# A change to a kernel

A Trainium2 kernel in Tile. Each change is traced through the code before it is run; then its result is given, and at the end why.

## The inputs

The reference program's inputs, by name, type and shape:

~~~text
x: float32 [2, 128, 64, 64]
L0_conv_embed_w: float32 [128, 128]
L0_conv_embed_b: float32 [128]
L0_conv_outc_w: float32 [128, 128]
L0_conv_outc_b: float32 [128]
L0_conv_ln_g: float32 [2, 128]
L0_conv_ln_b: float32 [2, 128]
L0_conv_in_w: float32 [2, 512, 128]
L0_conv_conv_w: float32 [2, 256, 1, 4]
L0_conv_conv_b: float32 [2, 256]
L0_conv_xproj_w: float32 [2, 40, 256]
L0_conv_dtproj_w: float32 [2, 256, 8]
L0_conv_dtproj_b: float32 [2, 256]
L0_conv_A_log: float32 [2, 256, 16]
L0_conv_ssm_D: float32 [2, 256]
L0_conv_mout_w: float32 [2, 128, 256]
L0_conv_ffn_w1: float32 [2, 512, 128]
L0_conv_ffn_b1: float32 [2, 512]
L0_conv_ffn_w2: float32 [2, 128, 512]
L0_conv_ffn_b2: float32 [2, 128]
L1_conv_Wq: float32 [128, 128, 3, 3]
L1_conv_bq: float32 [128]
L1_conv_Wk: float32 [128, 128, 3, 3]
L1_conv_bk: float32 [128]
L1_conv_Wv: float32 [128, 128, 3, 3]
L1_conv_bv: float32 [128]
L1_conv_Wo: float32 [128, 128, 1, 1]
L1_conv_bo: float32 [128]
L2_conv_wq: float32 [128, 128]
L2_conv_bq: float32 [128]
L2_conv_wk: float32 [128, 128]
L2_conv_bk: float32 [128]
L2_conv_wv: float32 [128, 128]
L2_conv_bv: float32 [128]
L2_conv_gamma: float32 [1]
L3_conv_conv_w: float32 [4, 128, 128, 3, 3]
L3_conv_conv_b: float32 [4, 128]
L3_conv_attn_in_w: float32 [384, 128]
L3_conv_attn_in_b: float32 [384]
L3_conv_attn_out_w: float32 [128, 128]
L3_conv_attn_out_b: float32 [128]
L3_conv_ln_g: float32 [128]
L3_conv_ln_b: float32 [128]
L3_conv_fus_w: float32 [128, 512]
L3_conv_fus_b: float32 [128]
~~~

## The kernel

This version passes the check below. Parts that the changes do not touch are left out, as marked.

~~~python
from contextlib import ExitStack
import concourse.bass as bass
from concourse import mybir
from concourse._compat import with_exitstack
F32 = mybir.dt.float32
AF = mybir.ActivationFunctionType
ALU = mybir.AluOpType
AX = mybir.AxisListType
PSUM = bass.MemoryType.PSUM
ACT = mybir.EngineType.Activation
B, C, H, W = 2, 128, 64, 64
N = H * W
P = 128
CH = 512
NCH = N // CH
RPC = CH // W
NL = 2
DS = 16
DI = 2 * C
NJ = DI // P
R = (C + 15) // 16
NX = R + 2 * DS
KC = 4
NH = 8
HD = C // NH
SCALES = (1, 2, 4, 8)
NS = len(SCALES)
LN_EPS = 1e-5
EXP_LN_SET = "natural_log_exp_and_others"
K_ID, K_CM, K_HS, K_VS, K_ONE = 0, 128, 256, 512, 528
NK = 656
_VEC = [("embed_b", 1), ("outc_b", 1)]
# ... lines 33 to 41 left out
VEC, NV = {}, 0
# ... lines 43 to 46 left out
NWL = 1872
WL_Z, WL_XP, WL_MO, WL_W1, WL_W2 = (i - DI for i in (WL_IN + DI, WL_XP, WL_MO, WL_W1, WL_W2))
WS_O, WS_Q, WS_K, WS_V, WS_IN, WS_OUT, WS_FUS = 0, 128, 256, 384, 512, 896, 1024
NWA = WS_IN
WS_IN, WS_OUT, WS_FUS = (i - NWA for i in (WS_IN, WS_OUT, WS_FUS))
NWS = 1536
@with_exitstack
def tile_conv_seq(ctx: ExitStack, tc, x, consts, vecs, wemb, wlay, wconv, wdt, wqkv, wsmall, wms, out):
    nc = tc.nc
    kp = ctx.enter_context(tc.tile_pool(name="const", bufs=1))
    kc = kp.tile([P, NK], F32, name="kc")
    vec = kp.tile([P, NV], F32, name="vec")
    xt = kp.tile([P, B, H + 2, W + 2], F32, name="xt")
    nc.sync.dma_start(kc, consts)
    nc.sync.dma_start(vec, vecs)
    def xv(b, c):
        return xt[:, b, 1 + c * RPC : 1 + (c + 1) * RPC, 1 : W + 1]
    def rows(ap):
        return ap.rearrange("p (h w) -> p h w", w=W)
    for b in range(B):
        nc.gpsimd.memset(xt[:, b, 0, :], 0.0)
        nc.gpsimd.memset(xt[:, b, H + 1, :], 0.0)
        nc.gpsimd.memset(xt[:, b, 1 : H + 1, 0:1], 0.0)
        nc.gpsimd.memset(xt[:, b, 1 : H + 1, W + 1 : W + 2], 0.0)
    def load_x(b, c):
        nc.sync.dma_start(xv(b, c), x[b, :, c * RPC : (c + 1) * RPC, :])
    ud = ctx.enter_context(tc.tile_pool(name="ufold", bufs=1, space=bass.MemoryType.DRAM))
    ufold = [ud.tile([P, 18, C], F32, name=f"ufold{k}") for k in range(3)]
    dkept = [ud.tile([P, 6, 18 * 16], F32, name=f"dkept{k}") for k in range(4)]
# ... lines 76 to 78 left out
    def v1(name, i=0):
        return vec[:, VEC[name] + i : VEC[name] + i + 1]
    def pick(row, k, m=P):
        return ident[:k, row : row + 1].to_broadcast([k, m])
    layers, scans = ctx.enter_context(ExitStack()), ctx.enter_context(ExitStack())
    with tc.manual_schedule(), ExitStack() as s:
        wp = layers.enter_context(tc.tile_pool(name="l0w", bufs=1))
        spl = layers.enter_context(tc.tile_pool(name="l0t", bufs=1))
        mm = layers.enter_context(tc.tile_pool(name="l0mm", bufs=2, space=PSUM))
        yp = layers.enter_context(tc.tile_pool(name="l0y", bufs=1, space=PSUM))
        sp = scans.enter_context(tc.tile_pool(name="l0s", bufs=1, side="right"))
        bc = scans.enter_context(tc.tile_pool(name="l0bc", bufs=1, space=PSUM, side="right"))
        dap = scans.enter_context(tc.tile_pool(name="l0da", bufs=4, space=PSUM, side="right"))
        dp = s.enter_context(tc.tile_pool(name="l0d", bufs=2, space=bass.MemoryType.DRAM))
        we = wp.tile([P, 2, C], F32, name="we")
        nc.sync.dma_start(we, wemb)
        sel = wp.tile([P, 32], F32, name="sel")
        nc.vector.tensor_reduce(sel, ident.rearrange("p (q m) -> p m q", q=4), AX.X, ALU.add)
        fsel = wp.tile([P, 4, 4, 32], F32, name="fsel")
        for g in range(4):
            nc.vector.tensor_copy(fsel[:, g], ident[:, 32 * g : 32 * g + 32].unsqueeze(1).to_broadcast([P, 4, 32]))
        def four(g):
            return fsel[:, g].rearrange("p q d -> p (q d)")
# ... lines 102 to 104 left out
        def load_layer(l):
            cw = sp.tile([P, KC + 1, DI], F32, name="cw", tag="h", bufs=5)
            nc.sync.dma_start(cw[:, KC, :], wlay[l][:, :DI])
            nc.sync.dma_start(cw[:, :KC, :].rearrange("p k d -> p (k d)"), wconv[l : l + 1, :].to_broadcast([P, KC * DI]))
            cws.append(cw)
            w = wp.tile([P, NWL - DI], F32, name=f"wl{l}")
            nc.sync.dma_start(w, wlay[l][:, DI:])
            d = wp.tile([R, DI], F32, name=f"wd{l}")
            nc.sync.dma_start(d, wdt[l])
            wl.append(w), wd.append(d)
        def prepare(l):
            an = wp.tile([P, NJ * DS], F32, name=f"an{l}")
            nc.scalar.activation(an, vec[:, VEC[f"A_log{l}"] : VEC[f"A_log{l}"] + NJ * DS], AF.Exp)
            nc.vector.tensor_scalar(an, an, -1.0, None, ALU.mult)
            a = wp.tile([P, NJ, 4, 4], F32, name=f"am{l}")
            for g in range(4):
                pa = mm.tile([P, NJ, DS], F32, name="pa", tag="mm")
# ... lines 122 to 125 left out
            u, cw = wp.tile([P, KC, DI], F32, name=f"wu{l}"), cws[l]
# ... lines 127 to 130 left out
        def load_rest():
            for which in range(3):
                raw = sp.tile([P, 3, 3, C], F32, name="raw", tag="h", bufs=5)
                nc.sync.dma_start(raw.rearrange("p y x c -> p (y x) c"), wqkv[:, which])
                raws.append(raw)
            for c in range(NCH):
                load_x(1, c)
# ... lines 138 to 143 left out
        def fold(which):
            g = [raws[which][:, :, k, :] for k in range(3)]
            lo, hi = (sp.tile([P, 3, 3, C], F32, name=n, tag="h", bufs=5) for n in ("ulo", "uhi"))
# ... lines 147 to 160 left out
        NI, NST, NSL = len(items), 8, 32
        st = [{} for _ in items]
        carries = {}
        prev_xn = [None]
        def has(i):
            return 0 <= i < NI
        def vl(name, i, k=0):
            return v1(f"{name}{items[i][1]}", k)
        def tv(i):
            b, _, c = items[i]
            return xv(b, c)
        def mmt(name, p=P):
            return mm.tile([p, CH], F32, name=name, tag="mm")
        def embed(i):
            if items[i][1] == 0:
                st[i]["pe"] = mmt("pe")
                nc.tensor.matmul(st[i]["pe"], lhsT=we[:, 0, :], rhs=tv(i), start=True, stop=True)
        def embed_out(i):
            if items[i][1] == 0:
                nc.scalar.activation(tv(i), rows(st[i].pop("pe")), AF.Identity, bias=v1("embed_b"))
        def ln_centre(w, k, i):
            pc = w["pc", k] = mmt("pc")
            nc.tensor.matmul(pc, lhsT=cm, rhs=tv(i), start=True, stop=True)
        def ln_square(w, k, i):
            if "sq" not in w:
                w["sq"] = spl.tile([P, 2, CH], F32, name="sq", tag="sq")
                w["cen"] = spl.tile([P, 2, CH], F32, name="cen", tag="cen")
            pc = w.pop(("pc", k))
            nc.scalar.activation(w["sq"][:, k, :], pc, AF.Square)
            nc.scalar.copy(w["cen"][:, k, :], pc)
        def ln_var(w, n):
            var = w["var"] = mmt("var", 2)
            for k in range(n):
                at = K_VS + 8 - k
                nc.tensor.matmul(var[:n], lhsT=kc[:, at : at + n], rhs=w["sq"][:, k, :], start=(k == 0), stop=(k == n - 1))
        def ln_eps(w, n):
            w["ve"] = spl.tile([2, CH], F32, name="ve", tag="ve")
            nc.scalar.activation(w["ve"][:n], w.pop("var")[:n], AF.Identity, bias=eps[:n])
        def ln_rs(w, n):
            w["rs"] = spl.tile([2, CH], F32, name="rs", tag="rs")
            nc.scalar.activation(w["rs"][:n], w["ve"][:n], AF.Ln)
            nc.scalar.activation(w["rs"][:n], w["rs"][:n], AF.Exp, scale=-0.5)
            w["nt"] = spl.tile([2, CH], F32, name="nt", tag="nt")
            nc.scalar.activation(w["nt"][:n], w["rs"][:n], AF.Square)
        def ln_newton(w, n):
            nt = w["nt"][:n]
            nc.gpsimd.tensor_tensor(nt, nt, w["ve"][:n], ALU.mult)
            nc.scalar.activation(nt, nt, AF.Identity, bias=c15[:n], scale=-0.5)
        def ln_step(w, n):
            rs = w["rs"][:n]
            nc.gpsimd.tensor_tensor(rs, rs, w["nt"][:n], ALU.mult)
        def ln_spread(w, k, n):
            w["pr", k] = mmt("pr")
            nc.tensor.matmul(w["pr", k], lhsT=pick(k, n), rhs=w["rs"][:n], start=True, stop=True)
        def ln_scale(w, k, i):
            cen = w["cen"][:, k, :]
            nc.vector.scalar_tensor_tensor(cen, cen, vl("ln_g", i), w.pop(("pr", k)), ALU.mult, ALU.mult)
        def ln_shift(w, k, i, second):
            if second:
                dst = st[i]["x2"] = spl.tile([P, CH], F32, name="x2", tag="x2")
            else:
                xn = st[i]["xn"] = sp.tile([P, KC - 1 + CH], F32, name="xn", tag="xn", bufs=2)
                if items[i][2] == 0:
                    nc.gpsimd.memset(xn[:, : KC - 1], 0.0)
                else:
                    nc.gpsimd.tensor_copy(xn[:, : KC - 1], prev_xn[0][:, CH : CH + KC - 1])
                prev_xn[0] = xn
                dst = xn[:, KC - 1 :]
            nc.scalar.activation(dst, w["cen"][:, k, :], AF.Identity, bias=vl("ln_b", i))
        def pu_taps(i, j, ks):
            w = st[i]
            if ks[0] == 0:
                if j == 0:
                    w["u"] = sp.tile([P, NJ, CH], F32, name="u", tag="u", bufs=3)
                w["pu"] = mmt("pu")
            for k in ks:
                nc.tensor.matmul(
                    w["pu"], lhsT=wu[items[i][1]][:, k, j * P : (j + 1) * P], rhs=w["xn"][:, k : k + CH],
                    start=(k == 0), stop=(k == KC - 1),
                )
        def pu_out(i, j):
            nc.scalar.activation(st[i]["u"][:, j, :], st[i].pop("pu"), AF.Identity, bias=vl("conv_b", i, j))
        def pz_mm(i, j):
            if j == 0:
                st[i]["z"] = spl.tile([P, NJ, CH], F32, name="z", tag="z", bufs=2)
            at = WL_Z + j * P
            st[i]["pz"] = mmt("pz")
            nc.tensor.matmul(st[i]["pz"], lhsT=wl[items[i][1]][:, at : at + P], rhs=st[i]["xn"][:, KC - 1 :], start=True, stop=True)
        def pz_out(i, j):
            nc.scalar.copy(st[i]["z"][:, j, :], st[i].pop("pz"))
        def silu(i, n):
            for o in [st[k][key] for k, key in ((n, "u"), (i, "z")) if has(k)]:
                nc.scalar.activation(o, o, AF.Silu)
            nc.scalar.preload_act_table_set(EXP_LN_SET)
        def xproj(i):
            w = st[i]
            pd = w["pd"] = mmt("pd", NX)
            for j in range(NJ):
                at = WL_XP + j * NX
                nc.tensor.matmul(pd, lhsT=wl[items[i][1]][:, at : at + NX], rhs=w["u"][:, j, :], start=(j == 0), stop=(j == NJ - 1))
        def xproj_out(i):
            st[i]["dbl"] = sp.tile([NX, CH], F32, name="dbl", tag="dbl")
            nc.scalar.copy(st[i]["dbl"], st[i].pop("pd"))
        def spread_bc(i, k):
            if k == 0:
                st[i]["dr"] = dp.tile([2 * DS, CH], F32, name="dr", tag="dr")
                nc.sync.dma_start(st[i]["dr"], st[i]["dbl"][R:])
            dr = st[i]["dr"]
            o = st[i]["bc", k] = sp.tile([P, 4, CH], F32, name=("bb", "cb")[k], tag=("bb", "cb")[k], bufs=2)
            for q in range(4):
                src = dr[k * DS + 4 * q : k * DS + 4 * q + 4, :].rearrange("(o m) f -> o (m f)", o=1)
                nc.sync.dma_start(o[32 * q : 32 * q + 32].rearrange("p m f -> p (m f)"), src.to_broadcast([32, 4 * CH]))
        def dtproj(i, j):
            st[i]["pt", j] = mmt("pt")
            nc.tensor.matmul(st[i]["pt", j], lhsT=wd[items[i][1]][:, j * P : (j + 1) * P], rhs=st[i]["dbl"][:R], start=True, stop=True)
        def soft_plus(i):
            w = st[i]
            w["dt"] = sp.tile([P, NJ, CH], F32, name="dt", tag="dt", bufs=2)
            for j in range(NJ):
                nc.scalar.activation(w["dt"][:, j, :], w.pop(("pt", j)), AF.Softplus, bias=vl("dt_b", i, j))
            nc.scalar.preload_act_table_set(EXP_LN_SET)
        def dt_end(i):
            w = st[i]
            w["dtu"] = sp.tile([P, NJ, CH], F32, name="dtu", tag="dtu", bufs=2)
            nc.gpsimd.tensor_tensor(w["dtu"], w["dt"], w["u"], ALU.mult)
        def spread_dt(g):
            i, s_ = divmod(g, NST)
            o = st[i]["dtb", s_] = sp.tile([P, CH], F32, name="dtb", tag="dtb", bufs=4)
            k = 32 * (s_ % 4)
            for q in range(4):
                nc.sync.dma_start(o[32 * q : 32 * q + 32, :], st[i]["dt"][k : k + 32, s_ // 4, :])
        def spread_dtu(g):
            i, s_ = divmod(g, NST)
            pdu = st[i]["pdu", s_] = bc.tile([P, CH], F32, name="pdu", tag="bc")
            nc.tensor.matmul(pdu, lhsT=four(s_ % 4), rhs=st[i]["dtu"][:, s_ // 4, :], start=True, stop=True)
        def times_b(g):
            i, s_ = divmod(g, NST)
            h = st[i]["h", s_] = sp.tile([P, 4, CH], F32, name="h", tag="h", bufs=5)
            pdu = st[i].pop(("pdu", s_))
            nc.vector.tensor_tensor(h, st[i]["bc", 0], pdu.unsqueeze(1).to_broadcast([P, 4, CH]), ALU.mult)
        def decay(t):
            g, m = divmod(t, 4)
            i, s_ = divmod(g, NST)
            j, gg = divmod(s_, 4)
            da = st[i]["da", s_, m] = dap.tile([P, CH], F32, name="da", tag="da")
            nc.scalar.activation(da, st[i]["dtb", s_], AF.Exp, scale=am[items[i][1]][:, j, gg, m : m + 1])
        def scan(t):
# ... lines 308 to 311 left out
            if (b, l) not in carries:
                carries[b, l] = sp.tile([P, NJ, 4, 4], F32, name="carry", tag="carry", bufs=2)
                nc.gpsimd.memset(carries[b, l], 0.0)
            h, da = st[i]["h", s_], st[i].pop(("da", s_, m))
            nc.vector.tensor_tensor_scan(h[:, m, :], da, h[:, m, :], carries[b, l][:, j, gg, m : m + 1], ALU.mult, ALU.add)
            if m == 3:
                nc.gpsimd.tensor_copy(carries[b, l][:, j, gg, :].unsqueeze(2), h[:, :, CH - 1 : CH])
                nc.gpsimd.tensor_tensor(h, h, st[i]["bc", 1], ALU.mult)
        def y_pair(g):
            i, s_ = divmod(g, NST)
            j, gg = divmod(s_, 4)
            if gg == 0:
                st[i]["py", j] = yp.tile([P, CH], F32, name="py", tag="y")
# ... lines 325 to 332 left out
        def y_out(i, j):
            u = st[i]["u"][:, j, :]
            nc.vector.scalar_tensor_tensor(u, u, vl("ssm_D", i, j), st[i].pop(("py", j)), ALU.mult, ALU.add)
        def gate(i):
            nc.gpsimd.tensor_tensor(st[i]["z"], st[i]["z"], st[i]["u"], ALU.mult)
        def mix_out(i):
            po = st[i]["po"] = mmt("po")
            for j in range(NJ):
                at = WL_MO + j * P
                nc.tensor.matmul(po, lhsT=wl[items[i][1]][:, at : at + P], rhs=st[i]["z"][:, j, :], start=(j == 0), stop=False)
            nc.tensor.matmul(po, lhsT=ident, rhs=tv(i), start=False, stop=True)
        def mix_add(i):
            nc.scalar.copy(tv(i), rows(st[i].pop("po")))
        def ffn_up(i, f):
            w = st[i]
            if f == 0:
                if i == NI - 1:
                    w["hid"] = spa.tile([P, 4, CH], F32, name="hid", tag="sc", bufs=3)
                else:
                    w["hid"] = sp.tile([P, 4, CH], F32, name="hid", tag="h", bufs=5)
            ph = mmt("ph")
            at = WL_W1 + f * P
            nc.tensor.matmul(ph, lhsT=wl[items[i][1]][:, at : at + P], rhs=w["x2"], start=True, stop=True)
            nc.scalar.activation(w["hid"][:, f, :], ph, AF.Identity, bias=vl("ffn_b1", i, f))
        def gelu(i):
            nc.scalar.activation(st[i]["hid"], st[i]["hid"], AF.Gelu)
            nc.scalar.preload_act_table_set(EXP_LN_SET)
        def ffn_down(i, fs):
            if fs[0] == 0:
                st[i]["pf"] = mmt("pf")
            for f in fs:
                at = WL_W2 + f * P
                nc.tensor.matmul(st[i]["pf"], lhsT=wl[items[i][1]][:, at : at + P], rhs=st[i]["hid"][:, f, :], start=(f == 0), stop=False)
            if fs[-1] == 3:
                nc.tensor.matmul(st[i]["pf"], lhsT=ident, rhs=tv(i), start=False, stop=True)
        def ffn_add(i):
            b, l, c = items[i]
            if l == NL - 1:
                xr = st[i]["xr"] = spl.tile([P, CH], F32, name="xr", tag="xr")
                nc.sync.dma_start(xr, x[b, :, c * RPC : (c + 1) * RPC, :].rearrange("c h w -> c (h w)"))
            nc.scalar.activation(tv(i), rows(st[i].pop("pf")), AF.Identity, bias=vl("ffn_b2", i))
        def out_mm(i):
            if items[i][1] == NL - 1:
                st[i]["po"] = mmt("po2")
                nc.tensor.matmul(st[i]["po"], lhsT=we[:, 1, :], rhs=tv(i), start=True, stop=False)
                nc.tensor.matmul(st[i]["po"], lhsT=ident, rhs=st[i].pop("xr"), start=False, stop=True)
        def out_add(i):
            if items[i][1] == NL - 1:
                nc.scalar.activation(tv(i), rows(st[i].pop("po")), AF.Identity, bias=v1("outc_b"))
            st[i].clear()
        def background(i):
            todo = [[] for _ in range(NSL)]
            def at(t, f, *a):
                todo[t].append((f, a))
# ... lines 387 to 391 left out
            if has(p):
                at(7, y_out, p, 1), at(7, gate, p)
                at(9, mix_out, p), at(11, mix_add, p)
            if has(n):
                at(0, pu_taps, n, 0, (0, 1)), at(1, pu_taps, n, 0, (2, 3)), at(2, pu_out, n, 0)
# ... lines 397 to 426 left out
        eps = wp.tile([P, 1], F32, name="eps")
        nc.gpsimd.memset(eps, LN_EPS)
        c15 = wp.tile([P, 1], F32, name="c15")
        nc.gpsimd.memset(c15, 1.5)
        NG, NT = NI * NST, NI * NSL
        def slot(i, todo, t_):
# ... lines 433 to 446 left out
            for f, a in todo[t_]:
                f(*a)
        for i in range(-2, NI):
            todo = background(i)
            for t_ in range(NSL):
                slot(i, todo, t_)
        todo = background(NI)
        for t_ in range(8):
            slot(NI, todo, t_)
        scans.close()
        wbig = ctx.enter_context(tc.tile_pool(name="wbig", bufs=1, side="right", reuse_waits="tile"))
        wa = wbig.tile([P, NWA], F32, name="wa")
        uw = wbig.tile([P, NS, 9, C], F32, name="uw", tag="wbig")
        nc.sync.dma_start(wa, wsmall[:, :NWA])
        QG = 256
        NB, NTH = P // 32, N // P // 2
        NU = 8 * N // QG
        LAG = 14
        spa = s.enter_context(tc.tile_pool(name="ata", bufs=1, reuse_waits="tile", side="right"))
        pss = s.enter_context(tc.tile_pool(name="atps", bufs=2, reuse_waits="tile", space=PSUM, side="right"))
        psq = s.enter_context(tc.tile_pool(name="atpq", bufs=1, reuse_waits="tile", space=PSUM, side="right"))
        runs = [(l, b) for l in range(2) for b in range(B)]
        sta = {}
        def put(dst, src, bias):
            nc.scalar.activation(dst, src, AF.Identity, bias=bias)
        def bias(r, which):
            return v1("b" + "qkv"[which] + "12"[runs[r][0]])
        where = {}
        def load(which, half):
            slot = sta["ring"] = (sta.get("ring", -1) + 1) % 3
            where[which, half] = slot
            nc.sync.dma_start(uw[:, slot], ufold[which][:, 9 * half : 9 * half + 9, :])
        dlo = uw[:, 3].rearrange("p a c -> p (a c)").rearrange("p (s y j) -> p s y j", s=4, j=16)
        def inputs(r, cc):
            dhi = sta["dhi"] = spa.tile([P, 2, 18, 16], F32, name="dhi", tag="d")
            d = [dlo[:, k] for k in range(4)] + [dhi[:, k] for k in range(2)]
            b = runs[r][1]
            def x1(k):
                return xt[:, b, 16 * cc : 16 * cc + 18, k : k + W - 3 : 4]
# ... lines 486 to 500 left out
        def keep(cc):
            nc.sync.dma_start(dkept[cc][:, :4, :], dlo.rearrange("p s y j -> p s (y j)"))
            nc.sync.dma_start(dkept[cc][:, 4:, :], sta["dhi"].rearrange("p s y j -> p s (y j)"))
        def fetch(cc):
            dhi = sta["dhi"] = spa.tile([P, 2, 18, 16], F32, name="dhi", tag="d")
            for k, d in enumerate((dlo[:, :2], dlo[:, 2:], dhi)):
                nc.sync.dma_start(d.rearrange("p s y j -> p s (y j)"), dkept[cc][:, 2 * k : 2 * k + 2, :])
        def products_by(which, w=None):
            pa = pss.tile([P, 4, QG], F32, name="pa", tag="s")
            pb = psq.tile([P, 2, QG], F32, name="pb", tag="q")
            for slot, dst in enumerate((pa[:, 2, :], pa[:, 0, :], pa[:, 3, :], pa[:, 1, :], pb[:, 0, :], pb[:, 1, :])):
                d = dlo[:, slot] if slot < 4 else sta["dhi"][:, slot - 4]
                for y in range(3):
                    rhs = d[:, y : y + 16, :].rearrange("p h j -> p (h j)")
                    lhsT = uw[:, where[which, slot // 3], 3 * (slot % 3) + y, :] if w is None else w[:, 3 * slot + y, :]
                    nc.tensor.matmul(dst, lhsT=lhsT, rhs=rhs, start=(y == 0), stop=(y == 2))
                yield
            return pa, pb
        def products(which):
            by = products_by(which)
            while True:
                try:
                    next(by)
                except StopIteration as end:
                    return end.value
        def outputs(pa, pb, dst, bias):
            tt, stt = nc.vector.tensor_tensor, nc.vector.scalar_tensor_tensor
            df = spa.tile([P, 2, QG], F32, name="df", tag="df")
# ... lines 529 to 539 left out
        def dense(r, which, at, n, ps):
            w = WS_Q + which * C
            rhs = xt[:, runs[r][1], 1 + at // W : 1 + (at + n) // W, 1 : W + 1]
            nc.tensor.matmul(ps, lhsT=wa[:, w : w + C], rhs=rhs, start=True, stop=True)
        NCC = N // (4 * QG)
        def chunks(r, which, to):
            for cc in range(NCC):
                dst = to(cc)
                if runs[r][0]:
                    pp = pss.tile([P, 2, CH], F32, name="pp", tag="s")
                    for i in range(2):
                        dense(r, which, (2 * cc + i) * CH, CH, pp[:, i, :])
                    put(dst.rearrange("p (a f) -> p a f", a=2), pp, bias(r, which))
                else:
                    pp = products(which)
                    if cc + 1 < NCC:
                        fetch(cc + 1)
                    outputs(*pp, [dst[:, i * QG : (i + 1) * QG] for i in range(4)], bias(r, which))
        def keys(r):
            k = sta["k"] = spa.tile([P, N], F32, name="k", tag="k")
            chunks(r, 1, lambda cc: k[:, cc * 4 * QG : (cc + 1) * 4 * QG])
        vs = {}
        def turned(cc):
            for i in range(2):
                pt = psa.tile([P, 4, P], F32, name="pvt", tag="acc")
                for a in range(4):
                    at = (4 * i + a) * P
                    nc.tensor.transpose(pt[:, a, :], vs[cc][:, at : at + P], ident)
                at = (2 * cc + i) * 4
                nc.scalar.copy(sta["vt"][:, at : at + 4, :], pt)
        def values(r):
            sta["vt"] = spa.tile([P, N // P, C], F32, name="vt", tag="vt")
            def to(cc):
                if cc > 1:
                    turned(cc - 2)
                vs[cc] = spa.tile([P, 4 * QG], F32, name="vs", tag="tr", bufs=2)
                return vs[cc]
            chunks(r, 2, to)
            turned(NCC - 2)
            turned(NCC - 1)
        def queries(r, cc):
            for i in range(4):
                sta["q", r, 4 * cc + i] = spa.tile([P, QG], F32, name="q", tag="q", bufs=5)
            outputs(*products(0), [sta["q", r, 4 * cc + i] for i in range(4)], bias(r, 0))
        def query(r, grp):
            ps = psq.tile([P, QG], F32, name="pqq", tag="q")
            dense(r, 0, grp * QG, QG, ps)
            q = sta["q", r, grp] = spa.tile([P, QG], F32, name="q", tag="q", bufs=5)
            put(q, ps, bias(r, 0))
        def score(r, u):
            grp, w = divmod(u, 8)
            it, c2 = divmod(w, 4)
            if c2 == 0:
                sta["mx"] = spa.tile([P, NCH // 2], F32, name="mx", tag="mx", bufs=2)
            if c2 % 2 == 0:
                sta["sc", r, u // 4, c2 // 2] = spa.tile([P, N // 2], F32, name="sc", tag="sc", bufs=3)
            pq = pss.tile([P, 2, CH], F32, name="pq", tag="s")
# ... lines 597 to 604 left out
        def exponentials(r, blk):
            scale = 1.0 if runs[r][0] else float(C) ** -0.5
            nm = spa.tile([P, 1], F32, name="nm", tag="nm", bufs=2)
            nc.vector.tensor_reduce(nm, sta["mx"], AX.X, ALU.max)
            nc.vector.tensor_scalar(nm, nm, -scale, None, ALU.mult)
            sm = sta["sm", r, blk] = spa.tile([P, 2], F32, name="sm", tag="sm", bufs=2)
            for hh in range(2):
                sc = sta["sc", r, blk, hh]
                nc.scalar.activation(sc, sc, AF.Exp, bias=nm, scale=scale, accum_out=sm[:, hh : hh + 1])
        def turn(r, blk, hh):
            grp, it = divmod(blk, 2)
            if hh == 0:
                if it == 0:
                    sta["rec", r, grp] = sp.tile([P, 2], F32, name="rec", tag="rec", bufs=2)
                rec = sta["rec", r, grp][:, it : it + 1]
                nc.vector.tensor_reduce(rec, sta.pop(("sm", r, blk)), AX.X, ALU.add)
                nc.vector.reciprocal(rec, rec)
            if it == 0:
                sta["pt", r, grp, hh] = sp.tile([P, QG // 32, NTH, 32], F32, name="pt", tag="pt", bufs=4)
            pt = sta["pt", r, grp, hh]
            tr = spa.tile([P, NB, NTH, 32], F32, name="tr", tag="tr", bufs=2)
            nc.vector.transpose(tr, sta.pop(("sc", r, blk, hh)).rearrange("p (t r f) -> p r t f", r=NB, f=32))
            for t in range(NB):
                for ib in range(NB):
# ... lines 629 to 631 left out
                    if t == 0:
                        nc.gpsimd.tensor_copy(dst, src)
                    elif t == 1:
                        nc.scalar.dma_start(dst, src)
                    else:
                        nc.sync.dma_start(dst, src)
        def product(r, u):
            grp, w = divmod(u, 8)
            if w == 0:
                sta["po", r, grp] = psa.tile([P, QG], F32, name="po", tag="acc")
            for jt in range(4 * w, 4 * w + 4):
                rhs = sta["pt", r, grp, jt // NTH][:, :, jt % NTH, :]
                nc.tensor.matmul(sta["po", r, grp], lhsT=sta["vt"][:, jt, :], rhs=rhs, start=(jt == 0), stop=(jt == N // P - 1))
        def diagonals(r, grp):
            for it in range(2):
                dg = sta["dg", it] = sp.tile([P, P], F32, name="dg", tag="dg", bufs=2)
                nc.vector.tensor_scalar(dg, ident, sta["rec", r, grp][:, it : it + 1], None, ALU.mult)
        def spread(r, grp):
            pr = psm.tile([P, QG], F32, name="pr", tag="m")
            for it in range(2):
                nc.tensor.matmul(pr[:, it * P : (it + 1) * P], lhsT=ones, rhs=sta["dg", it], start=True, stop=True)
            rb = sta["rb", r, grp] = sp.tile([P, QG], F32, name="rb", tag="rb", bufs=2)
            nc.scalar.copy(rb, pr)
        def xg(r, grp):
            l, b = runs[r]
            if l:
                k = QG // W
                return xt[:, b, 1 + grp * k : 1 + (grp + 1) * k, 1 : W + 1]
            cc, i = divmod(grp, 4)
            return xt[:, b, 1 + 16 * cc : 17 + 16 * cc, 1 + i : W + 1 : 4]
        def divide(r, grp):
            on = sta["on", r, grp] = sp.tile([P, QG], F32, name="on", tag="on")
            nc.vector.tensor_tensor(on, sta.pop(("po", r, grp)), sta.pop(("rb", r, grp)), ALU.mult)
            if runs[r][0]:
                nc.vector.scalar_tensor_tensor(xg(r, grp), rows(on), v1("gamma"), xg(r, grp), ALU.mult, ALU.add)
        def finish_mm(r, grp):
            if not runs[r][0]:
                sta["p2", r, grp] = psm.tile([P, QG], F32, name="p2", tag="m")
                nc.tensor.matmul(sta["p2", r, grp], lhsT=wa[:, WS_O : WS_O + C], rhs=sta["on", r, grp], start=True, stop=True)
        def finish(r, grp):
            if not runs[r][0]:
                nc.vector.scalar_tensor_tensor(xg(r, grp), sta.pop(("p2", r, grp)).rearrange("p (h w) -> p h w", w=16), v1("bo1"), xg(r, grp), ALU.add, ALU.add)
        def in_turn(f, u0):
            r, u = divmod(now - u0, NU)
            if 0 <= r < len(runs):
                f(r, u)
        NALL = len(runs) * NU
        LO, HI = 0, 1
        once = ExitStack()
        uv = once.enter_context(tc.tile_pool(name="ato", bufs=1, reuse_waits="tile", side="right")).tile([P, 18, C], F32, name="uv")
        def beginning():
# ... lines 683 to 688 left out
            for i in range(4):
                sta["q", 0, i] = spa.tile([P, QG], F32, name="q", tag="q", bufs=5)
# ... lines 691 to 693 left out
            k = sta["k"] = spa.tile([P, N], F32, name="k", tag="k")
            sta["vt"] = spa.tile([P, N // P, C], F32, name="vt", tag="vt")
            for cc in range(NCC):
# ... lines 697 to 699 left out
                if cc % 2 == 0:
                    both = spa.tile([P, 2, 4 * QG], F32, name="vs", tag="tr", bufs=2)
                vs[cc] = both[:, cc % 2, :]
                pp = yield from products_by(2, uv)
                ahead = inputs(0, cc + 1) if cc + 1 < NCC else []
                for f in ahead[:8]:
                    f()
# ... lines 707 to 711 left out
        for k in range(8, 2 * NSL):
            if k == NSL:
                todo = background(NI + 1)
            for _ in range(int(beside[k - 8]) if k - 8 < len(beside) else 0):
                next(steps, None)
            slot(NI + k // NSL, todo, k % NSL)
        for _ in steps:
            pass
        once.close()
        layers.close()
        sp = s.enter_context(tc.tile_pool(name="ats", bufs=1, reuse_waits="tile"))
        psa = s.enter_context(tc.tile_pool(name="atpa", bufs=2, reuse_waits="tile", space=PSUM))
        psm = s.enter_context(tc.tile_pool(name="atpm", bufs=1, reuse_waits="tile", space=PSUM))
        for now in range(NALL + LAG + 10):
            r, u = divmod(now, NU)
            w = now % 8
            if now < NALL:
                if u == 0:
                    if r == 2:
                        wm = wbig.tile([P, NS, 9, C], F32, name="wm", tag="wbig")
# ... lines 732 to 793 left out
    with ExitStack() as s, tc.manual_schedule():
        sp = s.enter_context(tc.tile_pool(name="mss", bufs=1, reuse_waits="tile"))
        mm = s.enter_context(tc.tile_pool(name="msmm", bufs=3, reuse_waits="tile", space=PSUM))
        pac = s.enter_context(tc.tile_pool(name="mspa", bufs=1, reuse_waits="tile", space=PSUM))
        pwp = s.enter_context(tc.tile_pool(name="mspw", bufs=1, reuse_waits="tile", space=PSUM))
        ws = sp.tile([P, NWS - NWA], F32, name="ws")
        nc.sync.dma_start(ws, wsmall[:, NWA:])
        spread = sp.tile([P, NS, P], F32, name="spread")
        spr = sp.tile([P, NS, NH], F32, name="spr")
        nc.vector.tensor_reduce(spr, ident.rearrange("p (s h t) -> p t h s", s=NS, h=NH), AX.X, ALU.add)
        for ti in range(NS):
            src = spr[:, ti, :].unsqueeze(2).to_broadcast([P, NH, HD])
            nc.vector.tensor_copy(spread[:, ti, :].rearrange("p (h d) -> p h d", h=NH), src)
        mean = sp.tile([P, 32], F32, name="mean")
        nc.vector.tensor_scalar(mean, ones[:, :32], 1.0 / P, None, ALU.mult)
        wout = ws[:, WS_OUT : WS_OUT + C]
        wt = sp.tile([P, C], F32, name="wt")
        wc = sp.tile([P, C], F32, name="wc")
        pt = mm.tile([P, CH], F32, name="pwt", tag="mm")
        nc.tensor.transpose(pt[:, :C], wout, ident)
        nc.scalar.copy(wt, pt[:, :C])
        pt = mm.tile([P, CH], F32, name="pwc", tag="mm")
        nc.tensor.matmul(pt[:, :C], lhsT=wt, rhs=cm, start=True, stop=True)
        nc.scalar.copy(wc, pt[:, :C])
        bcen = sp.tile([P, 1], F32, name="bcen")
        pt = mm.tile([P, CH], F32, name="pbc", tag="mm")
        nc.tensor.matmul(pt[:, :1], lhsT=cm, rhs=v1("attn_out_b"), start=True, stop=True)
        nc.scalar.copy(bcen, pt[:, :1])
        wfus = sp.tile([P, NS, C], F32, name="wfus")
        wf = ws[:, WS_FUS : WS_FUS + NS * C].rearrange("p (s c) -> p s c", s=NS)
        nc.vector.tensor_scalar(wfus, wf, v1("ln_g3"), None, ALU.mult)
        bfus = sp.tile([P, 1], F32, name="bfus")
        pt = mm.tile([P, CH], F32, name="pbf", tag="mm")
        for si in range(NS):
            nc.tensor.matmul(pt[:, :1], lhsT=wf[:, si, :], rhs=v1("ln_b3"), start=(si == 0), stop=(si == NS - 1))
        nc.vector.tensor_tensor(bfus, pt[:, :1], v1("fus_b"), ALU.add)
        eps = sp.tile([P, 1], F32, name="eps")
        nc.gpsimd.memset(eps, LN_EPS)
        c15 = sp.tile([P, 1], F32, name="c15")
        nc.gpsimd.memset(c15, 1.5)
        b4 = sp.tile([P, 1], F32, name="b4")
        nc.vector.tensor_scalar(b4, v1("conv_b3", 1), 0.25, None, ALU.mult)
        wgt = {}
        for si in (2, 3):
            wgt[si] = sp.tile([P, SCALES[si]], F32, name=f"wgt{si}")
            for k in range(SCALES[si]):
                w = (k + 0.5) / SCALES[si] - 0.5
                nc.gpsimd.memset(wgt[si][:, k : k + 1], w if w > 0 else w + 1.0)
        items = [(b, c) for b in range(B) for c in range(NCH)]
        NI = len(items)
        st = [{} for _ in items]
        low = {}
        coarse = {}
        def has(i):
            return 0 <= i < NI
        def mmt(name):
            return mm.tile([P, CH], F32, name=name, tag="mm")
        def means(b):
            prev, off = xt[:, b], 1
            for si in range(1, NS):
                sc_ = SCALES[si]
                hh = H // sc_
                t1 = sp.tile([P, 2 * hh, hh], F32, name=f"t1_{si}", tag="prod", bufs=6)
                sm = sp.tile([P, hh, hh], F32, name=f"sm_{si}", tag=f"fl{si}")
                e = off + 2 * hh
                nc.vector.tensor_tensor(t1, prev[:, off:e, off:e:2], prev[:, off:e, off + 1 : e : 2], ALU.add)
                nc.vector.tensor_tensor(sm, t1[:, 0 : 2 * hh : 2, :], t1[:, 1 : 2 * hh : 2, :], ALU.add)
                xs = coarse["xs", si] = sp.tile([P, hh + 2, hh + 2], F32, name=f"xs_{si}", tag=f"xs{si}")
                nc.gpsimd.memset(xs, 0.0)
                nc.scalar.activation(xs[:, 1 : hh + 1, 1 : hh + 1], sm, AF.Copy, scale=1.0 / (sc_ * sc_))
                prev, off = sm, 0
        def coarse_conv(si, r0):
            hh = H // SCALES[si]
            if r0 == 0:
                coarse["fl", si] = sp.tile([P, hh, hh], F32, name=f"fl_{si}", tag=f"fl{si}")
            rn = min(hh, CH // hh)
            pcv = mmt("pcs")[:, : rn * hh]
            xs = coarse["xs", si]
            for tap in range(9):
                dy, dx = divmod(tap, 3)
                nc.tensor.matmul(
                    pcv, lhsT=wm[:, si, tap, :], rhs=xs[:, r0 + dy : r0 + dy + rn, dx : dx + hh], start=(tap == 0), stop=(tap == 8)
                )
            dst = coarse["fl", si][:, r0 : r0 + rn, :]
            src = pcv.rearrange("p (h w) -> p h w", w=hh)
            if si == 1:
                nc.scalar.activation(dst, src, AF.Identity, bias=b4, scale=0.25)
            else:
                nc.scalar.activation(dst, src, AF.Identity, bias=v1("conv_b3", si))
        def columns(si):
# ... lines 884 to 886 left out
            df = sp.tile([P, hh, hh - 1], F32, name=f"df_{si}", tag="prod", bufs=6)
            nc.vector.tensor_tensor(df, fl[:, :, 1:], fl[:, :, : hh - 1], ALU.subtract)
            lo = sp.tile([P, hh + 2, W], F32, name=f"lo_{si}", tag=f"lo{si}")
# ... lines 890 to 900 left out
            if si > 1:
                di = sp.tile([P, hh + 1, W], F32, name=f"di_{si}", tag=f"di{si}")
                nc.vector.tensor_tensor(di, lo[:, 1:, :], lo[:, : hh + 1, :], ALU.subtract)
            low[si] = lo, di
        def conv(i, taps):
            b, c = items[i]
            if not taps:
                return
            if taps[0] == 0:
                st[i]["pf"] = mmt("pf")
            for tap in taps:
                dy, dx = divmod(tap, 3)
                rhs = xt[:, b, c * RPC + dy : (c + 1) * RPC + dy, dx : dx + W]
                nc.tensor.matmul(st[i]["pf"], lhsT=wm[:, 0, tap, :], rhs=rhs, start=(tap == 0), stop=(tap == 8))
        def conv_out(i):
            nc.scalar.activation(st[i]["f"][:, 0, :], st[i].pop("pf"), AF.Identity, bias=v1("conv_b3", 0))
        def features(i):
            b, c = items[i]
            f = st[i]["f"] = sp.tile([P, NS, CH], F32, name="f", tag="f", bufs=3)
            fv, (lo, _) = rows(f[:, 1, :]), low[1]
            for k in range(2):
                far = 4 * c + 2 * k
                nc.gpsimd.tensor_scalar(fv[:, k::2, :], lo[:, 4 * c + 1 : 4 * c + 5, :], 3.0, None, ALU.mult)
                nc.gpsimd.tensor_tensor(fv[:, k::2, :], fv[:, k::2, :], lo[:, far : far + 4, :], ALU.add)
            for si in (2, 3):
                n, h = RPC // SCALES[si], SCALES[si] // 2
                shape = [P, n, h, W]
                fv, (lo, di) = f[:, si, :].rearrange("p (n k w) -> p n k w", n=n, w=W), low[si]
                for k in range(2):
                    half, r = fv[:, :, k * h : (k + 1) * h, :], n * c + k
                    w = wgt[si][:, k * h : (k + 1) * h].unsqueeze(1).unsqueeze(3).to_broadcast(shape)
                    nc.gpsimd.tensor_tensor(half, di[:, r : r + n, :].unsqueeze(2).to_broadcast(shape), w, ALU.mult)
                    nc.gpsimd.tensor_tensor(half, half, lo[:, r : r + n, :].unsqueeze(2).to_broadcast(shape), ALU.add)
        def project(i, m, si):
            pq = mmt("pqkv")
            at = WS_IN + m * C
            nc.tensor.matmul(pq, lhsT=ws[:, at : at + C], rhs=st[i]["f"][:, si, :], start=True, stop=True)
# ... lines 938 to 941 left out
            if m == 2:
                v = st[i]["v", si] = sp.tile([P, CH], F32, name="v", tag="v", bufs=5)
                nc.scalar.activation(v, pq, AF.Identity, bias=v1("attn_in_b", m))
                return
            if si == 0:
                st[i][name] = sp.tile([P, NS, CH], F32, name=name, tag=name)
            nc.scalar.activation(st[i][name][:, si, :], pq, AF.Identity, bias=v1("attn_in_b", m))
        def product(i, ti):
            pr = st[i]["prod", ti] = sp.tile([P, NS, CH], F32, name="prod", tag="prod", bufs=6)
            k = st[i].pop(("k", ti)).unsqueeze(1).to_broadcast([P, NS, CH])
            nc.vector.scalar_tensor_tensor(pr, k, v1("attn_in_b", 1), st[i]["q"], ALU.add, ALU.mult)
        def scores(i, ti):
            if ti == 0:
                st[i]["psc"] = pac.tile([P, CH], F32, name="psc", tag="acc")
            pr, at = st[i].pop(("prod", ti)), K_HS + P - ti
            for si in range(NS):
                nc.tensor.matmul(
                    st[i]["psc"][32 * si : 32 * si + 32, :], lhsT=kc[:, at : at + 32], rhs=pr[:, si, :],
                    start=(ti == 0), stop=(ti == NS - 1), tile_position=(0, 32 * si),
                )
        G4 = CH // NS
        def soft_max(i):
            tt = st[i]["tt"] = sp.tile([P, CH], F32, name="tt", tag="tt")
            nc.vector.transpose(tt, st[i].pop("psc"))
            tv = tt.rearrange("p (g t) -> p g t", t=NS)
            mx = sp.tile([P, G4], F32, name="mx4", tag="sm4")
            nc.vector.tensor_reduce(mx, tv, AX.X, ALU.max)
            nc.vector.tensor_tensor(tv, tv, mx.unsqueeze(2).to_broadcast([P, G4, NS]), ALU.subtract)
        def soft_exp(i):
            tt = st[i]["tt"]
            nc.scalar.activation(tt, tt, AF.Exp, scale=float(HD) ** -0.5)
        def soft_sum(i):
            tt = st[i].pop("tt")
            tv = tt.rearrange("p (g t) -> p g t", t=NS)
            sm = sp.tile([P, G4], F32, name="sm4", tag="sm4")
            nc.vector.tensor_reduce(sm, tv, AX.X, ALU.add)
            nc.vector.reciprocal(sm, sm)
            nc.vector.tensor_tensor(tv, tv, sm.unsqueeze(2).to_broadcast([P, G4, NS]), ALU.mult)
            st[i]["at"] = sp.tile([P, CH], F32, name="at", tag="at")
            nc.vector.transpose(st[i]["at"], tt)
        def weights(i, ti):
            pw = st[i]["pw"] = pwp.tile([P, NS, CH], F32, name="pw", tag="pw")
            for si in range(NS):
                r = slice(32 * si, 32 * si + 32)
                nc.tensor.matmul(
                    pw[:, si, :], lhsT=spread[r, ti, :], rhs=st[i]["at"][r, :], start=True, stop=True, tile_position=(32 * si, 0)
                )
        def weighted(i, ti):
            o = st[i]["ov", ti] = sp.tile([P, NS, CH], F32, name="ov", tag="prod", bufs=6)
            v = st[i].pop(("v", ti)).unsqueeze(1).to_broadcast([P, NS, CH])
            nc.vector.tensor_tensor(o, v, st[i].pop("pw"), ALU.mult)
        def add_ov(eng, i, a, b):
            o = st[i]["ov", a]
            eng.tensor_tensor(o, o, st[i].pop(("ov", b)), ALU.add)
        def mix_out(i, si):
            w = st[i]
            if si == 0:
                w["cen"] = sp.tile([P, NS, CH], F32, name="cen", tag="cen")
                w["sq"] = sp.tile([P, NS, CH], F32, name="sq", tag="prod", bufs=6)
            po = mmt("po")
            nc.tensor.matmul(po, lhsT=cm, rhs=w["f"][:, si, :], start=True, stop=False)
            nc.tensor.matmul(po, lhsT=wc, rhs=w["ov", 0][:, si, :], start=False, stop=True)
            nc.scalar.activation(w["sq"][:, si, :], po, AF.Square, bias=bcen)
            nc.scalar.activation(w["cen"][:, si, :], po, AF.Identity, bias=bcen)
        def variance(i):
            w = st[i]
            pva = w["pva"] = pac.tile([P, CH], F32, name="pva", tag="acc")
            for si in range(NS):
                nc.tensor.matmul(
                    pva[32 * si : 32 * si + 32, :], lhsT=mean, rhs=w["sq"][:, si, :], start=True, stop=True,
                    tile_position=(0, 32 * si),
                )
            rs = w["rs"] = sp.tile([P, CH], F32, name="rs", tag="rs")
            nc.scalar.activation(rs, pva, AF.Ln, bias=eps)
            nc.scalar.activation(rs, rs, AF.Exp, scale=-0.5)
            w["nt"] = sp.tile([P, CH], F32, name="nt", tag="tt")
            nc.scalar.activation(w["nt"], rs, AF.Square)
        def newton(i):
            w = st[i]
            nc.vector.scalar_tensor_tensor(w["nt"], w.pop("pva"), LN_EPS, w["nt"], ALU.add, ALU.mult)
            nc.scalar.activation(w["nt"], w["nt"], AF.Identity, bias=c15, scale=-0.5)
            nc.vector.tensor_tensor(w["rs"], w["rs"], w["nt"], ALU.mult)
        def factors(i):
            w = st[i]
            prs = w["prs"] = pwp.tile([P, NS, CH], F32, name="prs", tag="pw")
            for si in range(NS):
                r = slice(32 * si, 32 * si + 32)
                nc.tensor.matmul(
                    prs[:, si, :], lhsT=ident[r, 32 * si : 32 * si + 1].to_broadcast([32, P]), rhs=w["rs"][r, :],
                    start=True, stop=True, tile_position=(32 * si, 0),
                )
        def normalise(i):
            w = st[i]
            nc.vector.tensor_tensor(w["cen"], w["cen"], w.pop("prs"), ALU.mult)
        def fuse(i, sis):
            w = st[i]
            if sis[0] == 0:
                w["pfus"] = pac.tile([P, CH], F32, name="pfus", tag="acc")
            for si in sis:
                nc.tensor.matmul(w["pfus"], lhsT=wfus[:, si, :], rhs=w["cen"][:, si, :], start=(si == 0), stop=(si == NS - 1))
            if sis[-1] < NS - 1:
                return
            b, c = items[i]
            ot = sp.tile([P, CH], F32, name="ot", tag="ot")
            nc.scalar.activation(ot, w["pfus"], AF.Identity, bias=bfus)
            nc.sync.dma_start(out[b, :, c * RPC : (c + 1) * RPC, :].rearrange("c h w -> c (h w)"), ot)
            w.clear()
        def period(n, extra):
            o, p, m, r = n - 1, n, n + 1, n + 2
            def do(i, f, *a):
                if has(i):
                    f(i, *a)
            def more(k):
                for f, a in extra.get((n, k), ()):
                    f(*a)
            do(r, features)
            do(r, conv, (0, 1))
            for ti in range(NS):
                do(m, product, ti)
                if ti == 0:
                    do(o, normalise)
                do(p, weights, ti)
                if ti + 2 < NS:
                    do(m, project, 1, ti + 2)
                if ti > 0:
                    do(m, scores, ti - 1)
                do(p, weighted, ti)
                if ti == 1 and has(p):
                    add_ov(nc.gpsimd, p, 0, 1)
                if ti == 0:
                    do(o, fuse, range(NS))
                do(r, conv, ((), (2, 3), (4, 5), (6, 7))[ti])
                more(ti)
            do(m, scores, NS - 1)
            if has(p):
                add_ov(nc.vector, p, 2, 3)
                add_ov(nc.vector, p, 0, 2)
            do(m, soft_max)
            do(r, conv, (8,))
            do(r, conv_out)
            for si in range(NS):
                do(m, project, 2, si)
            do(m, soft_exp)
            do(m, soft_sum)
            more(4)
            for si in range(NS):
                do(p, mix_out, si)
            more(5)
            do(p, variance)
            for si in range(NS):
                if si == 2:
                    do(p, newton)
                do(r, project, 0, si)
            do(r, project, 1, 0)
            do(p, factors)
            do(r, project, 1, 1)
            more(6)
        means(0)
        for r0 in (0, 16):
            coarse_conv(1, r0)
        coarse_conv(2, 0), coarse_conv(3, 0)
        for si in range(1, NS):
            columns(si)
        last = NCH - 3
        extra = {
            (last - 3, 4): [(means, (1,))],
            (last - 2, 1): [(coarse_conv, (1, 0))], (last - 2, 3): [(coarse_conv, (1, 16))],
            (last - 1, 1): [(coarse_conv, (2, 0))], (last - 1, 3): [(coarse_conv, (3, 0))],
            (last, 4): [(columns, (si,)) for si in range(1, NS)],
        }
        for n in range(-2, NI + 1):
            period(n, extra)
def _layout(i):
    import numpy as np
    def cols(a):
        a = a.reshape(-1, P, *a.shape[1:])
        return np.moveaxis(a, 1, 0).reshape(P, -1)
    f = {k[8:] if k.startswith("L0_conv_") else k: np.asarray(v) for k, v in i.items()}
    v = {"embed_b": f["embed_b"], "outc_b": f["outc_b"]}
    for l in range(NL):
        for name, key in (
            ("ln_g", "ln_g"), ("ln_b", "ln_b"), ("conv_b", "conv_b"), ("dt_b", "dtproj_b"), ("ssm_D", "ssm_D"),
            ("ffn_b1", "ffn_b1"), ("ffn_b2", "ffn_b2"), ("A_log", "A_log"),
        ):
            v[f"{name}{l}"] = f[key][l]
    for n in "qkvo":
        v[f"b{n}1"] = f[f"L1_conv_b{n}"]
    for n in "qkv":
        v[f"b{n}2"] = f[f"L2_conv_b{n}"]
    v["gamma"] = np.broadcast_to(f["L2_conv_gamma"], (P,))
    v["conv_b3"] = f["L3_conv_conv_b"].reshape(-1)
    for n in ("attn_in_b", "attn_out_b", "fus_b"):
        v[n] = f["L3_conv_" + n]
    v["ln_g3"], v["ln_b3"] = f["L3_conv_ln_g"], f["L3_conv_ln_b"]
    wlay = np.stack([
        np.concatenate([
            f["in_w"][l].T, cols(f["xproj_w"][l].T), cols(f["mout_w"][l].T), f["ffn_w1"][l].T, cols(f["ffn_w2"][l].T),
        ], axis=1)
        for l in range(NL)
    ])
    wsmall = [f["L1_conv_Wo"][:, :, 0, 0].T] + [f[f"L2_conv_w{n}"].T for n in "qkv"]
    wsmall += [f["L3_conv_attn_in_w"].T, f["L3_conv_attn_out_w"].T, cols(f["L3_conv_fus_w"].T)]
    consts = np.zeros((P, NK), np.float32)
    ch = np.arange(P)
    consts[ch, K_ID + ch] = 1.0
    consts[:, K_CM : K_CM + P] = np.eye(P) - 1.0 / P
    consts[ch, K_HS + P + 4 * (ch // HD)] = 1.0
    consts[:, K_VS + 8] = 1.0 / P
    consts[:, K_ONE : K_ONE + P] = 1.0
    return {
        "x": f["x"],
        "consts": consts,
        "vecs": np.concatenate([cols(v[n]) for n, _ in _VEC], axis=1),
        "wemb": np.stack([f["embed_w"].T, f["outc_w"].T], axis=1),
        "wlay": wlay,
        "wconv": f["conv_w"][:, :, 0, :].transpose(0, 2, 1).reshape(NL, KC * DI),
        "wdt": f["dtproj_w"].transpose(0, 2, 1),
        "wqkv": np.stack([f[f"L1_conv_W{n}"].transpose(1, 2, 3, 0).reshape(C, 9, C) for n in "qkv"], axis=1),
        "wsmall": np.concatenate(wsmall, axis=1),
        "wms": f["L3_conv_conv_w"].transpose(2, 0, 3, 4, 1).reshape(C, NS, 9, C),
    }
_ORDER = ["x", "consts", "vecs", "wemb", "wlay", "wconv", "wdt", "wqkv", "wsmall", "wms"]
def kernel(**inputs):
    import numpy as np
    import concourse.bacc as bacc
    import concourse.tile as tile
    from concourse.bass_utils import run_bass_kernel_spmd as run
    nc = bacc.Bacc("TRN2", target_bir_lowering=False, num_devices=1)
    laid = _layout(inputs)
    arrays, args = {}, []
    for name in _ORDER:
        a = np.ascontiguousarray(laid[name])
        arrays[f"in_{name}"] = a
        args.append(nc.dram_tensor(f"in_{name}", a.shape, mybir.dt.from_np(a.dtype), kind="ExternalInput").ap())
    args.append(nc.dram_tensor("out_0", (B, C, H, W), F32, kind="ExternalOutput").ap())
    with tile.TileContext(nc) as tc:
        tile_conv_seq(tc, *args)
    r = run(nc, [arrays], core_ids=[0])
    return r.results[0]["out_0"]
~~~

## The check

Each version is built for the chip and then run in the instruction-level simulator with its race detector on. The run must end, and the outputs must be finite and agree with the reference within bounds. A version can fail by a data race, a semaphore race, a deadlock, NaN or inf, wrong values, a read of memory that it has not written, or a refusal by the build. The simulator fills memory that was never written with NaN and refuses most reads of bytes that still belong to an earlier tile. Tile gives a tile its slot at its first write; tiles of one tag take their slots in the order in which the code first writes them, while other ready work may be reordered; a deadlock over slots is found when the kernel is built. The race detector takes semaphore waits and drains, with what follows from them, as order. Queue order serves between TensorE's matmuls and transposes, except in the row-tile case below; on another engine it does not order a compute instruction's write after an earlier compute instruction's read, whatever the distance. It also counts as data races, when nothing orders them, two engines on one PSUM bank and 32-partition quadrant, reads included; two matmuls from different row tiles of one tiling mode into one bank and quadrant; and two Pool instructions in which different Q7 cores both read or both write the same 16 partitions, the cores being counted from each operand's start partition. A wait on an engine's compute instruction covers its earlier compute instructions. Most reads of SBUF or PSUM bytes last written under another tensor's name are refused, padding included.

## Change 1, to the kernel above

~~~diff
--- before.py
+++ after.py
@@ -1036,7 +1036,7 @@
         def fuse(i, sis):
             w = st[i]
             if sis[0] == 0:
-                w["pfus"] = pac.tile([P, CH], F32, name="pfus", tag="acc")
+                w["pfus"] = mmt("pfus") if i == NI - 2 else pac.tile([P, CH], F32, name="pfus", tag="acc")
             for si in sis:
                 nc.tensor.matmul(w["pfus"], lhsT=wfus[:, si, :], rhs=w["cen"][:, si, :], start=(si == 0), stop=(si == NS - 1))
             if sis[-1] < NS - 1:
@@ -1093,9 +1093,34 @@
                     do(p, newton)
                 do(r, project, 0, si)
             do(r, project, 1, 0)
-            do(p, factors)
+            if p != NI - 2:
+                do(p, factors)
             do(r, project, 1, 1)
             more(6)
+        def ending():
+            o, p = NI - 2, NI - 1
+            for ti in range(NS):
+                weights(p, ti)
+                weighted(p, ti)
+                if ti == 1:
+                    add_ov(nc.gpsimd, p, 0, 1)
+            factors(o)
+            add_ov(nc.vector, p, 2, 3)
+            a, b = st[p]["ov", 0], st[p].pop(("ov", 2))
+            for si in range(NS):
+                nc.vector.tensor_tensor(a[:, si, :], a[:, si, :], b[:, si, :], ALU.add)
+            normalise(o)
+            for si in range(NS):
+                mix_out(p, si)
+            fuse(o, (0, 1))
+            variance(p)
+            fuse(o, (2, 3))
+            newton(p)
+            factors(p)
+            w = st[p]
+            for si in range(NS):
+                nc.vector.tensor_tensor(w["cen"][:, si, :], w["cen"][:, si, :], w["prs"][:, si, :], ALU.mult)
+                fuse(p, (si,))
         means(0)
         for r0 in (0, 16):
             coarse_conv(1, r0)
@@ -1109,8 +1134,9 @@
             (last - 1, 1): [(coarse_conv, (2, 0))], (last - 1, 3): [(coarse_conv, (3, 0))],
             (last, 4): [(columns, (si,)) for si in range(1, NS)],
         }
-        for n in range(-2, NI + 1):
+        for n in range(-2, NI - 1):
             period(n, extra)
+        ending()
 def _layout(i):
     import numpy as np
     def cols(a):
~~~

### Trace

1. The diff, hunk by hunk.
 - `fuse`: the accumulator `pfus` of item NI-2 moves from pool `pac` (tag "acc", one slot) to `mm` (tag "mm", `bufs=3`). Shape stays [P, CH], one 2 KiB bank.
 - `period`: `factors(p)` is skipped when p == NI-2, so `prs` (tag "pw", one slot of four banks) is not made there.
 - new `ending()`: o = NI-2, p = NI-1. It rewrites the work of two periods and touches tags "pw", "prod", "cen", "mm", "acc", "rs", "tt", "ot".
 - main loop: `range(-2, NI + 1)` becomes `range(-2, NI - 1)`, then `ending()`.

2. Numbers and coverage. `items = [(b, c) for b in range(B) for c in range(NCH)]` gives NI = 2 * 8 = 16, so o = 14 and p = 15. The first trip n = -2 has r = 0 only. A middle trip n = 5 has o = 4, p = 5, m = 6, r = 7 and is unchanged. The last trip n = 14 has o = 13, p = 14, m = 15, r = 16, and `has(16)` is false. Item 15 has its products, scores, softmax and v projections in n = 14. The old n = 15 and n = 16 did weights, mix, variance, newton and factors for 15, and normalise and fuse for 14 and 15. Each call appears once in `ending`, and the `extra` keys stop at n = 13. No work is lost.

3. Skipped `factors(14)`. Are `rs` of 14 and the "pw" slot still good when it runs late? `rs` of 14 is finished by `newton(14)` in n = 14. The next `rs` is made by `variance(15)`, after `factors(o)` in the code. For "pw": `weights(15, 0..3)` each write `pw`, and `weighted` pops and reads each one before the next. Then `prs` of 14 takes the slot, `normalise(o)` reads it, and `prs` of 15 comes later. This sequence closes on `normalise(o)` standing before `factors(p)`.

4. Tags "tt" and "at". `tt` of 15 is finished in `soft_sum(15)` before `variance(14)` makes `nt` with tag "tt" in the same trip. `nt` of 15 follows `newton(14)`. `at` of 15 is the last `at`, and `weights` reads it. Nothing overlaps.

5. Tag "prod", six slots. `ov` of 15 takes four tiles, with `add_ov(nc.gpsimd, p, 0, 1)` and the later adds reading 1, 3 and 2. Then `sq` of 15 takes a fifth. Earlier `prod` and `sq` tiles have all their readers in n = 14 or before. The split addition `a[:, si, :] + b[:, si, :]` is fp32 SBUF on the Vector engine, the same sum in four pieces.

6. Tag "acc", one slot. `psc` of 15 is consumed by `soft_max(15)`, and `pva` of 14 by `newton(14)`. `pva` of 15 is made in `variance(p)` and read in `newton(p)`. `pfus` of 15 comes in `fuse(p, (0,))`, after `newton(p)`. Since `pfus` of 14 stays open across `variance(p)`, its move to "mm" avoids holding this slot. That tag does not block.

7. Tag "cen". The tile comes from `w["cen"] = sp.tile([P, NS, CH], F32, name="cen", tag="cen")`, in `sp` opened with `name="mss", bufs=1` and with no `bufs` of its own, so there is one slot. `cen` of 14 is written in `mix_out(14, *)` in trip n = 14, scaled in place by `normalise(o)`, and read by the matmuls of `fuse(o, (0, 1))` and `fuse(o, (2, 3))`. In the old order `fuse(14)` sat in n = 15 near ti = 0, ahead of `mix_out(15, 0)`. In `ending`, the lines are:
 `normalise(o)`
 `for si in range(NS): mix_out(p, si)`
 `fuse(o, (0, 1))`
 `variance(p)`
 `fuse(o, (2, 3))`
 So the first write of `cen` of 15, the `nc.scalar.activation(w["cen"][:, si, :], po, AF.Identity, bias=bcen)` at si = 0, is coded before all four readers of `cen` of 14. The slot is free only after all accessors of the earlier tile, the last being the matmul with `rhs=w["cen"][:, 3, :]`.

8. Can those four matmuls run while that Scalar write waits? They write `pfus` of 14, now `mmt("pfus")`, tag "mm" with three slots. The "mm" tiles first written in `ending` are, in order, po(0), po(1), po(2), po(3), pfus. Every po has two Scalar readers: the `AF.Square` into `sq` and the `AF.Identity` into `cen`. With all earlier "mm" tiles gone, po(0..2) fill three slots. po(3) needs the slot of po(0), which needs both readers of po(0). The second is exactly the waiting write of `cen` of 15. `pfus` is first written after po(3) in its tag's order.

9. The cycle in full:
 - the write of `cen` of 15 at si = 0 waits for the release of `cen` of 14;
 - that release waits for the matmuls of `fuse(14)`, si = 0..3;
 - these wait for a "mm" slot for `pfus`, which comes after po(3);
 - po(3) waits for po(0) to be released;
 - po(0) is released only after the write of `cen` of 15 at si = 0.
 Reordering of other ready work does not help, since each edge is a slot or data edge, or the order of first writes within one tag. Would a fourth "mm" slot be hidden anywhere? The pool line reads `name="msmm", bufs=3`, and the PSUM banks are 3 + 1 + 4 = 8, all of them in use.

10. A second edge points the same way. `fuse(o, (2, 3))` stands behind `variance(p)` on the TensorEngine. `variance(p)` reads `sq` at si = 0..3, and `sq` at si = 3 reads po(3), which the previous step shows cannot be written. The Trainium skill, under its TensorE page, states that matmuls start and complete in program order, so if the traced order holds on that queue, this closes a loop even without the "mm" tag.

11. Remaining places. `fuse(p, (si,))` starts at si = 0, returns until si = 3, then writes `ot` and clears. `w["prs"]` is not popped but is read as [P, CH] slices from PSUM with `cen` from SBUF. The Trainium skill (PSUM page) allows a VectorE instruction one tensor input from PSUM, and there is one. `wfus`, `bfus` and `ot` keep their shapes. The values agree with the old arithmetic. The left-out parts of `features`, `project` and `columns` do not create `cen` or the po tiles; `mix_out`, `normalise` and `fuse` are printed whole.

12. Weighing. The arithmetic, the coverage of items and the tags "pw", "acc", "tt", "rs" and "prod" hold. The one-slot "cen" tag does not, because its new tile is first written before the old tile's last readers, and those readers need PSUM slots that only the new write can free. The cycle does not depend on timing and would be met while slots are being assigned, before any value or race could be looked at. The forecast is a deadlock over slots, found at the build.

Verdict before the run: it deadlocks (chance of passing: 4 in 100).

### Result

The version deadlocked.

~~~text
DeadlockException: Deadlock detected!
Tile cen_26809 (needed by I-26815, InstActivation from kernel.py::1005) is waiting for a slot of tag 'cen' (without tag= or offset=, a tile's tag is its name) of pool 'mss' (bufs=1); all of that tag's slots are held by cen_26734.
Tile po_26826 (needed by I-26827, InstMatmult from kernel.py::1002) is waiting for a slot of tag 'mm' of pool 'msmm' (bufs=3); all of that tag's slots are held by po_26811, po_26816, po_26821.
If the tiles on a line above must be live at the same time, raise bufs= for their tag or give some of them another tag.
  line 1203, in kernel: with tile.TileContext(nc) as tc:
~~~

## Trying a fix

Step 9 already has the cycle: cen_26809 is item 15's `cen`, held out by cen_26734, item 14's. The three held `po` tiles are item 15's po(0) to po(2), and po_26826 is po(3). Item 15's `cen` needs a slot that is already free.

~~~diff
--- before.py
+++ after.py
@@ -997,5 +997,8 @@
             w = st[i]
             if si == 0:
-                w["cen"] = sp.tile([P, NS, CH], F32, name="cen", tag="cen")
+                if i == NI - 1:
+                    w["cen"] = sp.tile([P, NS, CH], F32, name="cen", tag="f", bufs=3)
+                else:
+                    w["cen"] = sp.tile([P, NS, CH], F32, name="cen", tag="cen")
                 w["sq"] = sp.tile([P, NS, CH], F32, name="sq", tag="prod", bufs=6)
             po = mmt("po")
~~~

Item 15's `cen` follows the sixteen `f` tiles and takes the slot of item 13's `f`, last read by `mix_out(13)` in trip 13. The shape is the same, so no space is added. Its write no longer waits for `fuse(14)`; the `po` slots drain and `pfus` gets one. `sq`, `pva`, `prs`, `rs` and `nt` find released slots in code order. The remaining risk is a race or a slot fault that this deadlock hid. Chance of passing: 92 in 100.

The patched version passed the check.

The run confirms that item 15's `cen` gets a slot of tag "f" and that no slot fault, race or wrong value stood behind the deadlock; it was not run on a chip. The patch cures the fault. The only wait it adds is for the release of item 13's `f`, last read in trip 13, and it keeps the late `fuse` of item 14, its `pfus` in "mm" and the split tail. It gives up nothing of the change, only ties one `cen` to the "f" slots.

## Why change 1 failed

A slot passes to the next tile of its tag only when every accessor of the old tile is done, and tiles of one tag are first written in code order. The second rule comes from the check's text; the first fits the holders that the message names. Before the change, `fuse` of item 14 ran at `ti == 0` of trip 15, ahead of that trip's `mix_out` of item 15, so one "cen" slot was enough.

On a chip. The build stops while the instructions are being ordered, so no program exists and nothing reaches a chip.

The trace in hindsight. Steps 7 to 9 decided it, and they hold: the single "cen" slot, then the three "mm" slots that cannot drain.

Step 2 is false in "the `extra` keys stop at n = 13": `last = NCH - 3` is 5, so the last key is at n = 5. No work is lost all the same. Step 11 speaks of left-out parts of `features`, but that function is printed whole.

Step 10 named a second obstacle, the TensorE order of `fuse(o, (2, 3))` behind `variance(p)`. The patched version keeps that order and passes, so the order is no obstacle by itself: it could close a loop only while the write of item 15's `cen` had to wait for `fuse` of item 14. The step's own argument rests on po(3), which step 9 holds out only through the "mm" slots, so it does not show a loop "even without the "mm" tag".

To carry over. When code is reordered, check for each tag whether every accessor of the tile whose slot the next tile takes is coded before the first write of that next tile; with one slot that is the tile just before it. If not, check that none of those accessors waits, through a slot of any tag, through data or through its engine's order, for something that can come only after that write. Where one does, move it ahead of the write, add a slot, or give the new tile a slot that is released without them.
